# A change to a kernel

A Trainium2 kernel in raw Bass. Each change is traced through the code before it is run; then its result is given, and at the end why.

## The reference

~~~python
import numpy as np
import jax
import jax.numpy as jnp
def _softmax(x, axis=-1):
    return jax.nn.softmax(x, axis=axis)
def _gelu(x):
    return jax.nn.gelu(x, approximate=True)
def _silu(x):
    return jax.nn.silu(x)
def _sigmoid(x):
    return jax.nn.sigmoid(x)
def _layernorm(x, axis=-1, eps=1e-05):
    m = jnp.mean(x, axis=axis, keepdims=True)
    v = jnp.var(x, axis=axis, keepdims=True)
    return (x - m) / jnp.sqrt(v + eps)
def _scatter_add(tgt, idx, src, axis=0):
    return tgt.at[idx].add(src)
def _segment_sum(src, seg, n):
    return jax.ops.segment_sum(src, seg, n)
kernel_name = 'mk_seq_preln_d1_jaxref_r4_3fe075'
def setup_inputs(seed: int=0):
    np.random.seed(seed)
    _w = jnp.asarray
    def _L0_attn_setup():
        import math
        import jax, jax.numpy as jnp
        import numpy as np
        HIDDEN = 256
        NUM_HEADS = 16
        NUM_QUERIES = 2
        NUM_Q_HEADS = NUM_HEADS * NUM_QUERIES
        HEAD_DIM = 64
        Q_DIM = NUM_Q_HEADS * HEAD_DIM
        KV_DIM = NUM_HEADS * HEAD_DIM
        BATCH, SEQ = (4, 256)
        def _alibi_slopes(num_heads: int) -> np.ndarray:
            closest_pow2 = 2 ** int(math.floor(math.log2(num_heads)))
            base = 2.0 ** (-2.0 ** (-(math.log2(closest_pow2) - 3)))
            powers = np.arange(1, closest_pow2 + 1, dtype=np.float32)
            slopes = base ** powers
            if closest_pow2 != num_heads:
                extra_base = 2.0 ** (-2.0 ** (-(math.log2(2 * closest_pow2) - 3)))
                extra_powers = np.arange(1, 2 * (num_heads - closest_pow2) + 1, 2, dtype=np.float32)
                slopes = np.concatenate([slopes, extra_base ** extra_powers])
            return slopes[:num_heads].astype(np.float32)
        ALIBI_SLOPES = jnp.asarray(_alibi_slopes(NUM_Q_HEADS))
        key = jax.random.key(seed)
        k1, k2, k3 = jax.random.split(key, 3)
        inputs = jax.random.normal(k1, (BATCH, SEQ, HIDDEN), dtype=jnp.float32)
        W_qkv = jax.random.normal(k2, (HIDDEN, Q_DIM + 2 * KV_DIM), dtype=jnp.float32) * (1.0 / math.sqrt(HIDDEN))
        W_out = jax.random.normal(k3, (Q_DIM, HIDDEN), dtype=jnp.float32) * (1.0 / math.sqrt(Q_DIM))
        return {'inputs': inputs, 'W_qkv': W_qkv, 'W_out': W_out}
    _L0_attn_in = _L0_attn_setup()
    def _L0_ffn_setup():
        import jax, jax.numpy as jnp
        import numpy as np
        D_MODEL, D_FF, RANK = (256, 1024, 64)
        B, S = (4, 1024)
        key = jax.random.key(seed)
        ks = jax.random.split(key, 7)
        return {'x': jax.random.normal(ks[0], (B, S, D_MODEL), dtype=jnp.float32), 'U1': jax.random.normal(ks[1], (D_MODEL, RANK), dtype=jnp.float32) * 0.02, 'V1': jax.random.normal(ks[2], (RANK, D_FF), dtype=jnp.float32) * 0.02, 'b1': jnp.zeros((D_FF,), dtype=jnp.float32), 'U2': jax.random.normal(ks[3], (D_FF, RANK), dtype=jnp.float32) * 0.02, 'V2': jax.random.normal(ks[4], (RANK, D_MODEL), dtype=jnp.float32) * 0.02, 'b2': jnp.zeros((D_MODEL,), dtype=jnp.float32)}
    _L0_ffn_in = _L0_ffn_setup()
    _d = {'L0_attn_inputs': _L0_attn_in['inputs'], 'L0_attn_W_qkv': _L0_attn_in['W_qkv'], 'L0_attn_W_out': _L0_attn_in['W_out'], 'L0_ffn_U1': _L0_ffn_in['U1'], 'L0_ffn_V1': _L0_ffn_in['V1'], 'L0_ffn_b1': _L0_ffn_in['b1'], 'L0_ffn_U2': _L0_ffn_in['U2'], 'L0_ffn_V2': _L0_ffn_in['V2'], 'L0_ffn_b2': _L0_ffn_in['b2']}
    _x0 = _d['L0_attn_inputs']
    _d['L0_attn_inputs'] = jax.random.normal(jax.random.fold_in(jax.random.key(seed), 1), (16, 512, 256), dtype=_x0.dtype)
    del _x0
    return _d
def reference(L0_attn_inputs, L0_attn_W_qkv, L0_attn_W_out, L0_ffn_U1, L0_ffn_V1, L0_ffn_b1, L0_ffn_U2, L0_ffn_V2, L0_ffn_b2):
    def _L0_attn_ref(inputs, W_qkv, W_out):
        import math
        import jax, jax.numpy as jnp
        import numpy as np
        HIDDEN = 256
        NUM_HEADS = 16
        NUM_QUERIES = 2
        NUM_Q_HEADS = NUM_HEADS * NUM_QUERIES
        HEAD_DIM = 64
        Q_DIM = NUM_Q_HEADS * HEAD_DIM
        KV_DIM = NUM_HEADS * HEAD_DIM
        BATCH, SEQ = (4, 256)
        def _alibi_slopes(num_heads: int) -> np.ndarray:
            closest_pow2 = 2 ** int(math.floor(math.log2(num_heads)))
            base = 2.0 ** (-2.0 ** (-(math.log2(closest_pow2) - 3)))
            powers = np.arange(1, closest_pow2 + 1, dtype=np.float32)
            slopes = base ** powers
            if closest_pow2 != num_heads:
                extra_base = 2.0 ** (-2.0 ** (-(math.log2(2 * closest_pow2) - 3)))
                extra_powers = np.arange(1, 2 * (num_heads - closest_pow2) + 1, 2, dtype=np.float32)
                slopes = np.concatenate([slopes, extra_base ** extra_powers])
            return slopes[:num_heads].astype(np.float32)
        ALIBI_SLOPES = jnp.asarray(_alibi_slopes(NUM_Q_HEADS))
        B, S, _ = inputs.shape
        qkv = inputs @ W_qkv
        q = qkv[..., :Q_DIM].reshape(B, S, NUM_Q_HEADS, HEAD_DIM).transpose(0, 2, 1, 3)
        k = qkv[..., Q_DIM:Q_DIM + KV_DIM].reshape(B, S, NUM_HEADS, HEAD_DIM).transpose(0, 2, 1, 3)
        v = qkv[..., Q_DIM + KV_DIM:].reshape(B, S, NUM_HEADS, HEAD_DIM).transpose(0, 2, 1, 3)
        k = jnp.repeat(k, NUM_QUERIES, axis=1)
        v = jnp.repeat(v, NUM_QUERIES, axis=1)
        pos = jnp.arange(S)
        rel = (pos[None, :] - pos[:, None]).astype(jnp.float32)
        bias = ALIBI_SLOPES[:, None, None] * rel[None, :, :]
        scores = jnp.einsum('bhqd,bhkd->bhqk', q, k) / math.sqrt(HEAD_DIM)
        scores = scores + bias[None]
        causal = pos[:, None] >= pos[None, :]
        scores = jnp.where(causal[None, None], scores, -jnp.inf)
        attn = jax.nn.softmax(scores, axis=-1)
        out = jnp.einsum('bhqk,bhkd->bhqd', attn, v)
        out = out.transpose(0, 2, 1, 3).reshape(B, S, Q_DIM)
        return out @ W_out
    def _L0_ffn_ref(x, U1, V1, b1, U2, V2, b2):
        import jax, jax.numpy as jnp
        import numpy as np
        D_MODEL, D_FF, RANK = (256, 1024, 64)
        B, S = (4, 1024)
        P = jnp.einsum('bsd,dr->bsr', x, U1)
        H = jax.nn.gelu(jnp.einsum('bsr,rf->bsf', P, V1) + b1)
        Q = jnp.einsum('bsf,fr->bsr', H, U2)
        return jnp.einsum('bsr,rd->bsd', Q, V2) + b2
    x = L0_attn_inputs
    x = x + _L0_attn_ref(_layernorm(x, axis=-1), L0_attn_W_qkv, L0_attn_W_out)
    x = x + _L0_ffn_ref(_layernorm(x, axis=-1), L0_ffn_U1, L0_ffn_V1, L0_ffn_b1, L0_ffn_U2, L0_ffn_V2, L0_ffn_b2)
    return x
_drawn_inputs = setup_inputs
def setup_inputs(seed=0):
    import zlib
    import numpy as np
    out = dict(_drawn_inputs(seed))
    spreads = {'L0_ffn_b1': (0.0, 0.8), 'L0_ffn_b2': (0.0, 0.8)}
    factors = {'L0_ffn_U1': 8.0, 'L0_ffn_V1': 8.0, 'L0_ffn_U2': 8.0, 'L0_ffn_V2': 8.0}
    for name, (base, spread) in spreads.items():
        noise = np.random.default_rng([zlib.crc32(name.encode()), seed]).standard_normal(out[name].shape)
        drawn = base * np.exp(spread * noise) if base else spread * noise
        out[name] = jnp.asarray(drawn.astype(out[name].dtype))
    for name, factor in factors.items():
        out[name] = (out[name] * factor).astype(out[name].dtype)
    return out
~~~

## The kernel

This version passes the check below. Parts that the changes do not touch are left out, as marked.

~~~python
from contextlib import ExitStack
import concourse.bass as bass
from concourse import mybir
F32 = mybir.dt.float32
F16 = mybir.dt.float16
BF16 = mybir.dt.bfloat16
ALU = mybir.AluOpType
ACT = mybir.ActivationFunctionType
P = 128
D = 256
DC = D // P
S = 512
T = S // P
HD = 64
KV = 16
QD = 2 * KV * HD
KD = KV * HD
FF = 1024
FC = FF // P
RANK = 64
RING = 8
SEG = 5
AUG = 10
AUG0, MAX0 = 64, 96
ATT = 7
EPS = 1e-5
W_SCALE, WO_SCALE, FFN_SCALE = 16.0, 32.0, 8.0
Q_OUT = 1.0 / (W_SCALE * 8.0)
KV_OUT = 1.0 / W_SCALE
SCORE_BLOCKS = [[(0, 0, 0, 512)], [(1, 0, 0, 512)],
                [(0, 1, 0, 384), (0, 3, 384, 128)], [(1, 1, 0, 384), (1, 3, 384, 128)],
                [(0, 2, 0, 256), (1, 2, 256, 256)]]
P_AT = {(h, kt): (n, off) for n, blocks in enumerate(SCORE_BLOCKS) for h, kt, off, _ in blocks}
MAX_BLOCKS = [[(0, 3, 0)], [(0, 2, 0), (0, 0, 384)], [(0, 1, 0), (1, 1, 256)],
              [(1, 3, 0)], [(1, 2, 0), (1, 0, 384)]]
K_DMAS, Q_DMAS = 6, 4
MAX_SEG, K_SEG, V_SEG, O_SEG = 2, 0, 4, 4
OUT_RING, OUT_GROUP, OUT_LAG, OUT_SEG = 8, 4, 12, 4
X_LOAD = 1
ST1_AT = {(4 + t, 2): t for t in range(T)}
AG1_AT = {(4 + t, 3): t for t in range(T)}
VE1_AT, RS1_AT, NMR1_AT = (7, 4), (8, 2), (8, 4)
LN1_AT = {(9 + t, 3): t for t in range(T)}
RSTD2_AT = {(9 + t, 0): t for t in range(T)}
LN2_AT = {(9 + t, 2): t for t in range(T)}
LN2_T_AT = {(9 + t, 3): t for t in range(T)}
U1_AT = {(9 + t, 4): t for t in range(T)}
H_PAIRS = {(13, 1): 0, (15, 1): 1, (1, 1): 2, (3, 1): 3}
SPLIT_PAIRS = {(13, 2): 0, (15, 2): 1, (1, 2): 2, (3, 2): 3}
U2_PAIRS = {(14, 3): 0, (0, 3): 1, (2, 3): 2, (4, 3): 3}
END_H_PAIRS = {(13, 1): 0, (14, 1): 1, (15, 1): 2, (0, 1): 3}
END_SPLIT_PAIRS = {(13, 2): 0, (14, 2): 1, (15, 2): 2, (0, 2): 3}
END_U2_PAIRS = {(14, 3): 0, (15, 3): 1, (0, 3): 2, (1, 3): 3}
QF_AT, Y_AT, STORE_AT = (5, 0), (5, 3), 5
X_PAIRS = {(15, 3): 0, (15, 4): 1}
def before(s, n, lag):
    return divmod(SEG * s + n - lag, SEG)
def q_segment(s):
    return 2 if s % 2 else 1
def q_lag(s):
    return 1
def k_lag(s):
    return 1
def v_lag(s):
    return 1 if s >= 8 else 0
SKIP_BANK = (6, 7)
def projection_order():
# ... lines 68 to 95 left out
BANKS = 3
PROJ = {use: k % BANKS for k, use in enumerate(projection_order())}
MULTIPLES = (1, 2, 4, 8, 16, 32, 64, 80, 128, 192)
FREE = 1
FIRST, MID, LAST, TAIL = "first", "mid", "last", "tail"
def steps(mode):
    return range(STORE_AT + 1) if mode == TAIL else range(KV)
class Count:
    def __init__(self, i, regs=None, times=1, plus=0):
        self.i, self.regs, self.times, self.plus = i, regs, times, plus
    def __add__(self, n):
        return Count(self.i, self.regs, self.times, self.plus + n)
    __radd__ = __add__
    def __sub__(self, n):
        return self + -n
    def __mul__(self, n):
        return Count(self.i, self.regs, self.times * n, self.plus * n)
    __rmul__ = __mul__
    def __gt__(self, n):
        return bool(self.regs) or self.value() > n
    def value(self):
        return self.i * self.times + self.plus
def out_use(s):
    return (s - OUT_LAG) % KV // OUT_GROUP, (s - OUT_LAG) % KV % OUT_GROUP
def out_before(i, s):
    kv = s - ATT - 1
    return 16 * i + (kv - OUT_RING) // OUT_GROUP * OUT_GROUP + OUT_GROUP
def out_in(mode, s):
    return mode in (FIRST, MID) if s >= OUT_LAG else mode in (MID, LAST)
def in_stage(mode, s, lag):
    return s >= lag if mode == FIRST else s < lag if mode == LAST else mode == MID
def layer(nc, x, w_qkv, w_out, u1, v1, b1, u2, v2, b2, k_aug, q_aug, ident_d, ident_b_d, causal_d, out):
    B = x.shape[0]
    ctx = ExitStack()
    with ctx:
        def sb(name, shape, dt):
            return ctx.enter_context(nc.sbuf_tensor(name, shape, dt))
        def psum(name):
            return ctx.enter_context(nc.psum_tensor(name, [P, 512], F32))
        def sem(name):
            return ctx.enter_context(nc.semaphore(name))
# ... lines 137 to 144 left out
        ident = sb("ident", [P, P], F32)
        ident_b = sb("ident_bf16", [P, P], BF16)
        causal = sb("causal", [P, S], BF16)
        nhalf = sb("nhalf", [P, T], F32)
        qab = sb("q_operands", [P, 2, RING, 2, S], F16)
# ... lines 150 to 155 left out
        v_lo = sb("v_lo", [P, T, KV, HD], F16)
        p_f = sb("p_f32", [P, 3, 512], F32)
        p_hi = sb("p_hi", [P, 2, SEG, 512], F16)
        p_lo = sb("p_lo", [P, 2, SEG, 512], F16)
# ... lines 160 to 191 left out
        proj_bank = [psum(f"proj{b}") for b in range(BANKS)]
        w_in = [sem(f"w_in{n}") for n in range(4)]
        ident_in, const_in, split_hi, split_done, set_done = sem("ident_in"), sem("const_in"), sem("split_hi"), sem("split_done"), sem("set_done")
        zeroed, qaug_in, x_in, k_rows = sem("zeroed"), sem("qaug_in"), sem("x_in"), sem("k_rows_set")
        xres_in, y_out = [sem(f"xres_in{t}") for t in range(T)], sem("y_out")
        qdup_in = [sem(f"qdup_in{r}") for r in range(RING)]
        kdup_in = [sem(f"kdup_in{r}") for r in range(RING // 2)]
        kaug_in = [sem(f"kaug_in{r}") for r in range(RING // 2)]
        m_in = [sem("m_in0"), sem("m_in1")]
        ot_in = [sem("ot_in0"), sem("ot_in1")]
        pe_scores, pe_max, pe_av, pe_m = sem("pe_scores"), sem("pe_max"), sem("pe_av"), sem("pe_m")
        pe_ln1, pe_ln2, pe_q, pe_k, pe_v = sem("pe_ln1"), sem("pe_ln2"), sem("pe_q"), sem("pe_k"), sem("pe_v")
        pe_op, pe_pp, pe_h, pe_u2, pe_y = sem("pe_op"), sem("pe_pp"), sem("pe_h"), sem("pe_u2"), sem("pe_y")
        hi_q, hi_k, hi_v, hi_o, hi_m = sem("hi_q"), sem("hi_k"), sem("hi_v"), sem("hi_o"), sem("hi_m")
        hi_ln1, hi_ln2, hi_pp, hi_qf = sem("hi_ln1"), sem("hi_ln2"), sem("hi_pp"), sem("hi_qf")
        exp_done, hi_p, lo_p = sem("exp_done"), sem("hi_p"), sem("lo_p")
        gelu_done, hi_h, lo_h = sem("gelu_done"), sem("hi_h"), sem("lo_h")
        u_acc = sem("ffn_q_sum_done")
        max_done, lo_q, lo_k, lo_v, lo_o, lo_m = sem("max_done"), sem("lo_q"), sem("lo_k"), sem("lo_v"), sem("lo_o"), sem("lo_m")
        lo_ln1, lo_ln2, lo_pp, lo_qf = sem("lo_ln1"), sem("lo_ln2"), sem("lo_pp"), sem("lo_qf")
        recip_done, o_done, y_done, b2_done = sem("recip_done"), sem("o_done"), sem("y_done"), sem("b2_done")
        st1, ag1, ve1, rs1, xn_done = sem("ln1_stats"), sem("ln1_aggr"), sem("ln1_veps"), sem("ln1_rstd"), sem("ln1_done")
        nm1 = sem("ln1_neg_mean_rstd")
        acc_done, st2, ag2, ve2, rs2, x2n_done = sem("acc_done"), sem("ln2_stats"), sem("ln2_aggr"), sem("ln2_veps"), sem("ln2_rstd"), sem("ln2_done")
        gate = sem("gate")
        block = ctx.enter_context(nc.Block())
        def at(count):
            if not isinstance(count, Count):
                return count
            if not count.regs:
                return count.value()
            if not count.plus:
                return count.regs[count.times]
            count.regs["eng"].reg_add(count.regs["target"], count.regs[count.times], count.plus)
            return count.regs["target"]
        def max_place(s, n):
            return max_bank[(SEG * s + n) % 2], 2
        def iterations(name, eng, body):
            body(Count(0), FIRST)
            for i in range(1, B):
                body(Count(i), MID)
            body(Count(B), LAST)
            body(Count(B + 1), TAIL)
        def ffn_batch(i, s):
            return i - 1 if s >= 8 else i - 2
        def ffn_in(i, s):
            return 0 <= ffn_batch(i, s).value() < B
        def at_end(f):
            return f.value() == B - 1
        def h_pairs(i, s):
            return {} if not ffn_in(i, s) else END_H_PAIRS if at_end(ffn_batch(i, s)) else H_PAIRS
        def split_pairs(i, s):
            return {} if not ffn_in(i, s) else END_SPLIT_PAIRS if at_end(ffn_batch(i, s)) else SPLIT_PAIRS
        def u2_pairs(i, s):
            return {} if not ffn_in(i, s) else END_U2_PAIRS if at_end(ffn_batch(i, s)) else U2_PAIRS
        def h_place(f, c):
            return max_bank[c % 2] if at_end(f) else proj_bank[PROJ["h", c]]
        def u_place(f, pair):
            return score_bank[pair % 2] if at_end(f) else proj_bank[PROJ["u", pair]]
        def out_place(mode, s):
            if mode == LAST and s >= OUT_LAG - T:
                return (max_bank + score_bank)[out_use(s)[1]]
            return proj_bank[PROJ["out", s]]
        def x_src(b):
            return x[b].rearrange("(t p) d -> p t d", p=P)
        @block.sync
        def _(sp):
# ... lines 259 to 275 left out
            sp.dma_start(small[:, 1792:1792 + DC * RANK].rearrange("p (c r) -> p c r", r=RANK),
                         u1.rearrange("(c p) r -> p c r", p=P)).then_inc(w_in[3], 16)
            sp.dma_start(causal[:, :], causal_d).then_inc(const_in, 16)
            sp.dma_start(ident_b[:, :], ident_b_d).then_inc(const_in, 16)
            sp.dma_start(b1c[:, :], b1).then_inc(const_in, 16)
            sp.dma_start(b2b[:, :], b2.rearrange("(o d) -> o d", o=1).to_broadcast([P, D])).then_inc(const_in, 16)
# ... lines 282 to 284 left out
            def body(i, mode):
                for s in steps(mode):
                    g = i * KV + s
                    if mode in (FIRST, MID):
                        if s % 2 == 1:
                            r0 = (s - 1) % RING
                            if SEG * (i * KV + s - 7) > 0:
                                sp.wait_ge(pe_scores, at(SEG * (i * KV + s - 7)))
                            sp.dma_start(kb[AUG0:AUG0 + AUG, r0:r0 + 2, :],
                                         k_aug[:, s - 1:s + 1, :]).then_inc(kaug_in[r0 // 2], 16)
                            sp.wait_ge(hi_k, at(i * (KV // 2) + (s + 1) // 2))
                            for j in range(2):
                                mine = ks[0][j * HD:(j + 1) * HD, :]
                                sp.dma_start(kb[0:HD, r0 + j, :], mine).then_inc(kdup_in[r0 // 2], 16)
                                sp.dma_start(ka[HD:P, r0 + j, :], mine).then_inc(kdup_in[r0 // 2], 16)
                            sp.wait_ge(lo_k, at(i * (KV // 2) + (s + 1) // 2))
                            for j in range(2):
                                sp.dma_start(ka[0:HD, r0 + j, :], ks[1][j * HD:(j + 1) * HD, :]).then_inc(kdup_in[r0 // 2], 16)
                    if in_stage(mode, s, ATT + 2):
                        slot, kv = (s - 1) % 2, (s - ATT - 2) % KV
                        sp.wait_ge(lo_o, at(g - ATT - 1))
                        sp.sem_inc(gate, 1)
                        sp.dma_start_transpose(ot[:, kv % OUT_RING, :, :].rearrange("p a (t q) -> p (a t) q", q=P),
                                               o_hl[:, slot, :, :].rearrange("p a q -> p (a q)")).then_inc(ot_in[slot], 16)
                    if s % 4 == 2 and in_stage(mode, s, 6):
                        gr = i * 4 + (s - 6) // 4
                        sp.wait_ge(lo_m, at(gr + 1))
                        r0 = (s - 6) % RING
                        for part in range(2):
                            sp.dma_start(qb[MAX0 + part:MAX0 + part + 1, r0:r0 + 4, :, :].rearrange("o a b (t q) -> o (a b t) q", q=P),
                                         mt[part][:, :]).then_inc(m_in[(s - 6) // 4 % 2], 16)
                    if mode in (FIRST, MID):
                        r = s % RING
                        if s % 2 == 0 and SEG * (i * KV + s - 7) > 0:
                            sp.wait_ge(pe_scores, at(SEG * (i * KV + s - 7)))
                            sp.sem_inc(gate, 1)
                        sp.wait_ge(hi_q, at(g + 1))
                        for h in range(2):
                            mine = qs[0][h * HD:(h + 1) * HD, s % 2, :]
                            sp.dma_start(qab[0:HD, :, r, h, :], mine.unsqueeze(1).to_broadcast([HD, 2, S])).then_inc(qdup_in[r], 16)
                        sp.wait_ge(lo_q, at(g + 1))
                        for h in range(2):
                            sp.dma_start(qa[HD:P, r, h, :], qs[1][h * HD:(h + 1) * HD, s % 2, :]).then_inc(qdup_in[r], 16)
                    if s in range(OUT_LAG - 2, OUT_LAG + 2) and mode in (FIRST, MID):
                        t = s - (OUT_LAG - 2)
                        if 16 * i + t - 3 > 0:
                            sp.wait_ge(acc_done, at(16 * i + t - 3))
                        sp.dma_start(xacc[:, t, :], x_src(i.value())[:, t, :]).then_inc(xres_in[t], 16)
                    if s == X_LOAD and mode in (FIRST, MID):
                        sp.wait_ge(pe_ln1, at(2 * (i + 1)))
                        sp.dma_start(xt[:, :, :], x_src((i + 1).value() % B)).then_inc(x_in, 16)
                    if s == STORE_AT and ffn_in(i, s):
                        done = ffn_batch(i, s)
                        sp.wait_ge(y_done, at(2 * (done + 1) + FREE))
                        sp.dma_start(out[done.value()].rearrange("(t p) d -> p t d", p=P), x2[:, :, :]).then_inc(y_out, 16)
# ... lines 340 to 343 left out
        def _(pe):
# ... lines 345 to 347 left out
            pe.sem_inc(pe_y, FREE)
            def mm(out_ap, lhs, rhs, start, stop):
                return nc.tensor.matmul(out_ap, lhs, rhs, start=start, stop=stop, skip_group_check=True)
            def split_mm(out_ap, lhs, rhs, first=True, last=True):
                mm(out_ap, lhs[1], rhs[0], first, False)
                mm(out_ap, lhs[0], rhs[1], False, False)
                return mm(out_ap, lhs[0], rhs[0], False, last)
            pe.wait_ge(ident_in, 16)
            def transpose_x(b, pair):
                bank = proj_bank[PROJ["x", pair]]
                if pair == 0:
                    pe.wait_ge(xn_done, at(T * (b + 1)))
                for c in range(DC):
                    for t in range(2):
                        col = (c * 2 + t) * P
                        last = nc.tensor.transpose(bank[:, col:col + P], xt[:, 2 * pair + t, c * P:(c + 1) * P], ident[:, :])
                last.then_inc(pe_ln1, 1)
# ... lines 365 to 368 left out
            def body(i, mode):
                def next_proj(use, semaphore, count):
                    b = PROJ[use]
                    if b in proj_free:
                        read, times = proj_free[b]
                        pe.wait_ge(read, at(times))
                    proj_free[b] = (semaphore, count)
                    return proj_bank[b]
                def scores(s, n):
                    a = i * KV + s - ATT
                    r = (s - ATT) % RING
                    if n == 0:
                        if (s - ATT) % 4 == 0:
                            q4 = (s - ATT) // 4
                            pe.wait_ge(m_in[q4 % 2], at(32 * (2 * i + q4 // 2 + 1)))
                    if SEG * a + n - 1 > 0:
                        pe.wait_ge(exp_done, at(SEG * a + n - 1))
                    bank = score_bank[(SEG * s + n) % 2]
                    for h, kt, off, width in SCORE_BLOCKS[n]:
                        keys = slice(kt * P, (kt + 1) * P)
                        o = bank[:, off:off + width]
                        mm(o, ka[:, r, keys], qa[:, r, h, kt * P:S], True, False)
                        mm(o[:, 0:P], causal[:, S - P:S], ident_b[:, :], False, False)
                        last = mm(o, kb[:, r, keys], qb[:, r, h, kt * P:S], False, True)
                    last.then_inc(pe_scores, 1)
                def max_scores(s, n):
                    g = i * KV + s - 2
                    r = (s - 2) % RING
                    if n == 0:
                        use = 2 * i + (s - 2) // RING + 1
                        pe.wait_ge(qdup_in[r], at(Q_DMAS * 16 * use))
                        if s % 2 == 0:
                            pe.wait_ge(kdup_in[r // 2], at(K_DMAS * 16 * use))
                            pe.wait_ge(kaug_in[r // 2], at(16 * use))
                    bank, back = max_place(s, n)
                    if SEG * g + n + 1 - back > 0:
                        pe.wait_ge(max_done, at(SEG * g + n + 1 - back))
                    for h, qt, off in MAX_BLOCKS[n]:
                        width = (qt + 1) * P
                        last = mm(bank[:, off:off + width], qb[0:MAX0, r, h, qt * P:(qt + 1) * P],
                                  kb[0:MAX0, r, 0:width], True, True)
                    last.then_inc(pe_max, 1)
                def transpose_max(s):
                    gr = i * 4 + (s - 6) // 4
                    bank = next_proj(("max", s), lo_m, gr + 1)
                    pe.wait_ge(max_done, at(4 * SEG * (gr + 1)))
                    nc.tensor.transpose(bank[0:8 * T, 0:P], mcol[:, (s - 6) // 4 % 2, :, :].rearrange("p c t -> p (c t)"),
                                        ident[:, :]).then_inc(pe_m, 1)
                def attend(s, h):
                    a = i * KV + s - ATT - 1
                    kv, slot = (s - ATT - 1) % KV, (s - 1) % 2
                    if h == 0:
                        pe.wait_ge(lo_p, at(SEG * (a + 1)))
                        if kv % 8 == 0:
                            pe.wait_ge(lo_v, at(i * 8 + (4 if kv == 0 else 0)))
                    if 2 * a + h > 0:
                        pe.wait_ge(o_done, at(2 * a + h))
                    first = True
                    for qt in range(T):
                        for kt in range(qt + 1):
                            n, off = P_AT[h, kt]
                            cols = slice(off + (qt - kt) * P, off + (qt - kt + 1) * P)
                            o = o_bank[:, qt * (HD + 1):(qt + 1) * (HD + 1)]
                            mm(o, p_lo[:, slot, n, cols], v_hi[:, kt, kv, :], kt == 0, False)
                            mm(o[:, 0:HD], p_hi[:, slot, n, cols], v_lo[:, kt, kv, :], False, False)
                            last = mm(o, p_hi[:, slot, n, cols], v_hi[:, kt, kv, :], False, kt == qt)
                    last.then_inc(pe_av, 1)
                def project(bank, col, semaphore):
                    for c in range(DC):
                        last = split_mm(bank[:, :], [w[:, c, col:col + P] for w in wqkv],
                                        [v[:, c, :] for v in xnt], c == 0, c == DC - 1)
                    last.then_inc(semaphore, 1)
                def project_v(s):
                    t, half = s % 8, s // 8
                    bank = next_proj(("v", s), lo_v, i * 8 + half * 4 + t + 1)
                    col = QD + KD + half * 512
                    for c in range(DC):
                        last = split_mm(bank[:, :], [v[:, c, t * P:(t + 1) * P] for v in xnt],
                                        [w[:, c, col:col + 512] for w in wqkv], c == 0, c == DC - 1)
                    last.then_inc(pe_v, 1)
                def project_out(s):
                    group, t = out_use(s)
                    bank = next_proj(("out", s), acc_done, 16 * i + s - OUT_LAG + 1)
                    if t == 0:
                        for slot in range(2):
                            pe.wait_ge(ot_in[slot], at(16 * (8 * i + (s - OUT_LAG) // 2 + 2)))
                    for k in range(OUT_GROUP):
                        kv = OUT_GROUP * group + k
                        last = split_mm(bank[:, 0:D], [ot[:, kv % OUT_RING, part, t * P:(t + 1) * P] for part in range(2)],
                                        [w[:, kv, :] for w in wo], k == 0, k == OUT_GROUP - 1)
                    last.then_inc(pe_op, 1)
                def project_out_end():
                    pe.wait_ge(max_done, SEG * KV * B)
                    pe.wait_ge(exp_done, SEG * KV * B)
                    pe.wait_ge(ot_in[0], 16 * 8 * B)
                    pe.wait_ge(ot_in[1], 16 * (8 * B - 1))
# ... lines 465 to 474 left out
                def transpose_x2(t):
                    u = (i - 1) * 4 + t
                    bank = next_proj(("ln2", t), lo_ln2, u + 1)
                    pe.wait_ge(x2n_done, at(u + 1))
                    for c in range(DC):
                        last = nc.tensor.transpose(bank[:, c * P:(c + 1) * P], x2n[:, c * P:(c + 1) * P], ident[:, :])
                    last.then_inc(pe_ln2, 1)
                def ffn_p(t):
                    u = (i - 1) * 4 + t
                    bank = next_proj(("p", t), lo_pp, u + 1)
                    pe.wait_ge(lo_ln2, at(u + 1))
                    for c in range(DC):
                        last = split_mm(bank[0:RANK, 0:P], [w[:, c, :] for w in u1s],
                                        [v[:, c, :] for v in x2nt], c == 0, c == DC - 1)
                    last.then_inc(pe_pp, 1)
                def ffn_h(f, pair):
                    for c in (2 * pair, 2 * pair + 1):
# ... lines 492 to 501 left out
                        mm(bank[:, :], v1s[1][:, c * P:(c + 1) * P], pp[:, :], True, False)
                        mm(bank[:, :], v1s[0][:, c * P:(c + 1) * P], pp[:, :], False, True).then_inc(pe_h, 1)
                def ffn_u2(f, pair):
                    if at_end(f):
# ... lines 506 to 512 left out
                    for c in (2 * pair, 2 * pair + 1):
                        pe.wait_ge(hi_h, at(f * FC + c + 1))
                        mm(bank[:, :], u2s[:, c, :], h_hi[:, c % 2, :], c % 2 == 0, False)
                        pe.wait_ge(lo_h, at(f * FC + c + 1 + FREE))
                        mm(bank[:, :], u2s[:, c, :], h_lo[:, c % 2, :], False, c % 2 == 1).then_inc(pe_u2, 1)
                def ffn_y(f, pair):
                    bank = next_proj(("y", pair), y_done, 2 * f + pair + 1 + FREE)
                    if pair == 0:
                        pe.wait_ge(lo_qf, at(f + 1 + FREE))
                    for t in range(2):
                        tok = slice((2 * pair + t) * P, (2 * pair + t + 1) * P)
                        last = split_mm(bank[:, t * D:(t + 1) * D], [qf_hi[:, tok], qf_lo[:, tok]],
                                        [v[:, :] for v in v2s])
                    last.then_inc(pe_y, 1)
                for s in steps(mode):
# ... lines 528 to 534 left out
                    for n in range(SEG):
# ... lines 536 to 539 left out
                        if n == MAX_SEG and s % 4 == 2 and in_stage(mode, s, 6):
                            transpose_max(s)
                        if in_stage(mode, s, 2):
                            max_scores(s, n)
                        if (s, n) in X_PAIRS and mode in (FIRST, MID):
# ... lines 545 to 554 left out
                        if n == q_segment(s) and mode in (FIRST, MID):
                            if s == 0:
                                pe.wait_ge(lo_ln1, at(2 * (i + 1)))
                            project(next_proj(("q", s), lo_q, i * KV + s + 1), s * P, pe_q)
                        if n in (1, 3) and in_stage(mode, s, ATT + 1):
                            attend(s, n // 2)
                        if (s, n) in LN2_T_AT and mode != FIRST:
# ... lines 562 to 573 left out
        def _(act):
            def copy(out_ap, in_ap, scale=1.0):
                return nc.scalar.activation(out_ap, in_ap, ACT.Copy, scale=scale)
# ... lines 577 to 580 left out
            def high_x(b, pair):
                act.wait_ge(pe_ln1, at(2 * b + pair + 1))
                copy(xnt[0][:, :, pair * 256:(pair + 1) * 256],
                     proj_bank[PROJ["x", pair]][:, :].rearrange("p (c q) -> p c q", c=DC)).then_inc(hi_ln1, 1)
# ... lines 585 to 596 left out
                 FFN_SCALE).then_inc(split_hi, 1)
            act.wait_ge(const_in, 64)
            def body(i, mode):
                def proj(*use):
                    return proj_bank[PROJ[use]]
                def exponentiate(s, n):
                    count = SEG * (i * KV + s - ATT) + n
                    act.wait_ge(pe_scores, at(count + 1))
                    back = 2 if s == 0 and n < 2 else 3
                    if count - back + 1 > 0:
                        act.wait_ge(lo_p, at(count - back + 1))
                    k = SEG * s + n
                    nc.scalar.activation(p_f[:, k % 3, :], score_bank[k % 2][:, :], ACT.Exp).then_inc(exp_done, 1)
                def high_p(s, n):
                    a = i * KV + s - ATT
                    act.wait_ge(exp_done, at(SEG * a + n + 1))
                    if n == 0:
                        if 2 * (a - 1) > 0:
                            act.wait_ge(pe_av, at(2 * (a - 1)))
                    k = (SEG * s + n) % (SEG * KV)
                    copy(p_hi[:, s % 2, n, :], p_f[:, k % 3, :]).then_inc(hi_p, 1)
                def high_k(s):
                    act.wait_ge(pe_k, at(i * (KV // 2) + (s + 1) // 2))
                    landed = K_DMAS * 16 * (2 * i + (s - 3) // RING + 1)
                    if landed > 0:
                        act.wait_ge(kdup_in[(s - 3) % RING // 2], at(landed))
                    copy(ks[0][:, :], proj("k", s)[:, :], KV_OUT).then_inc(hi_k, 1)
                def high_q(s):
                    g = i * KV + s
                    act.wait_ge(pe_q, at(g + 1))
                    landed = Q_DMAS * 16 * (2 * i + (s - 2) // RING + 1)
                    if landed > 0:
                        act.wait_ge(qdup_in[(s - 2) % RING], at(landed))
                    copy(qs[0][:, s % 2, :], proj("q", s)[:, :], Q_OUT).then_inc(hi_q, 1)
                for s in steps(mode):
                    g = i * KV + s
                    if mode == FIRST and s == ATT:
                        act.wait_ge(set_done, 1)
                    for n in range(SEG):
                        if n == q_segment(s) + 1 and mode in (FIRST, MID):
                            high_q(s)
                        if n > 0 and in_stage(mode, s, ATT):
                            high_p(s, n - 1)
                        if n == 0 and in_stage(mode, s, ATT + 1):
                            if s > 0:
                                high_p(s - 1, SEG - 1)
                            else:
                                a = i * KV - ATT - 1
                                act.wait_ge(exp_done, at(SEG * (a + 1)))
                                copy(p_hi[:, 1, SEG - 1, :], p_f[:, (SEG * KV - 1) % 3, :]).then_inc(hi_p, 1)
                        if in_stage(mode, s, ATT):
                            exponentiate(s, n)
                        if n == MAX_SEG and s % 4 == 2 and in_stage(mode, s, 6):
                            gr = i * 4 + (s - 6) // 4
                            act.wait_ge(pe_m, at(gr + 1))
                            q4 = (s - 6) // 4 - 1
                            if 32 * (2 * i + q4 // 2 + 1) > 0:
                                act.wait_ge(m_in[q4 % 2], at(32 * (2 * i + q4 // 2 + 1)))
                            copy(mt[0][:, :], proj("max", s)[0:8 * T, 0:P], -1.0).then_inc(hi_m, 1)
                        if n == O_SEG and in_stage(mode, s, ATT + 1):
                            a, slot = g - ATT - 1, s % 2
                            landed = 16 * (8 * i + (s - ATT - 1) // 2)
                            if landed > 0:
                                act.wait_ge(ot_in[slot], at(landed))
# ... lines 661 to 695 left out
                        if n == V_SEG and s % 8 < 4 and mode in (FIRST, MID):
                            t, half = s % 8, s // 8
                            act.wait_ge(pe_v, at(i * 8 + half * 4 + t + 1))
                            if 2 * (i * KV + (0 if half else -8)) > 0:
                                act.wait_ge(pe_av, at(2 * (i * KV + (0 if half else -8))))
                            copy(v_hi[:, t, half * 8:(half + 1) * 8, 0:HD],
                                 proj("v", s)[:, :].rearrange("p (k d) -> p k d", d=HD), KV_OUT).then_inc(hi_v, 1)
# ... lines 703 to 710 left out
        def _(dve):
            def low(out_ap, bank, high, scale):
                return nc.vector.scalar_tensor_tensor(out=out_ap, in0=bank, scalar=scale, in1=high,
                                                      op0=ALU.mult, op1=ALU.subtract)
# ... lines 715 to 754 left out
            def low_x(b, pair):
                dve.wait_ge(hi_ln1, at(2 * b + pair + 1))
                cols = slice(pair * 256, (pair + 1) * 256)
                low(xnt[1][:, :, cols], proj_bank[PROJ["x", pair]][:, :].rearrange("p (c q) -> p c q", c=DC),
                    xnt[0][:, :, cols], 1.0).then_inc(lo_ln1, 1)
# ... lines 760 to 762 left out
            def body(i, mode):
                def proj(*use):
                    return proj_bank[PROJ[use]]
# ... lines 766 to 779 left out
                def add_out(to, s, of):
                    t = out_use(s)[1]
                    nc.vector.scalar_tensor_tensor(out=to[:, t, :], in0=out_place(mode, s)[:, 0:D], scalar=1.0 / WO_SCALE,
                                                   in1=of[:, t, :], op0=ALU.mult, op1=ALU.add).then_inc(acc_done, 1)
                def residual(s):
                    group, t = out_use(s)
                    dve.wait_ge(pe_op, at(16 * i + s - OUT_LAG + 1))
                    if group == 0:
                        dve.wait_ge(xres_in[t], at(16 * (i + 1)))
                        add_out(xacc, s, xacc)
                    elif group < KV // OUT_GROUP - 1:
                        add_out(xacc, s, xacc)
                    else:
                        if t == 0:
                            dve.wait_ge(y_out, at(16 * (i - 1) + FREE))
                        add_out(x2, s, xacc)
                def statistics(s):
                    t = out_use(s)[1]
                    u = (i - 1) * 4 + t
                    dve.wait_ge(acc_done, at(16 * i + s - OUT_LAG + 1))
                    nc.vector.bn_stats(bst2[:, t, :], x2[:, t, :]).then_inc(st2, 1)
                    dve.wait_ge(st2, at(u + 1))
                    dve.sem_inc(gate, 1)
                    nc.vector.bn_aggr(agg2[:, t, :], bst2[:, t, :]).then_inc(ag2, 1)
                    dve.wait_ge(ag2, at(u + 1))
                    nc.vector.tensor_scalar(veps2[:, t:t + 1], agg2[:, t, 1:2], EPS, None, ALU.add).then_inc(ve2, 1)
                def normalise(s, h):
                    a = i * KV + s - ATT - 1
                    dve.wait_ge(pe_av, at(2 * a + h + 1))
                    o = o_bank[:, 0:T * (HD + 1)].rearrange("p (t c) -> p t c", t=T)
                    nc.vector.reciprocal(rden[:, h, :], o[:, :, HD]).then_inc(recip_done, 1)
                    if h == 0:
                        if a > 1:
                            dve.wait_ge(lo_o, at(a - 1))
                    dve.wait_ge(recip_done, at(2 * a + h + 1))
                    nc.vector.tensor_tensor(o_f[:, (s - ATT - 1) % 2, :, h * HD:(h + 1) * HD], o[:, :, 0:HD],
                                            rden[:, h, :].unsqueeze(2).to_broadcast([P, T, HD]),
                                            ALU.mult).then_inc(o_done, 1)
                for s in steps(mode):
                    g = i * KV + s
                    for n in range(SEG):
# ... lines 821 to 867 left out
                        if ffn_in(i, s):
# ... lines 869 to 881 left out
                            if (s, n) == Y_AT:
                                for pair in range(2):
# ... lines 884 to 887 left out
                                    nc.vector.scalar_tensor_tensor(out=rows, in0=proj("y", pair)[:, :].rearrange("p (t d) -> p t d", d=D),
                                                                   scalar=1.0 / FFN_SCALE, in1=rows, op0=ALU.mult,
                                                                   op1=ALU.add).then_inc(y_done, 1)
                        if n in (1, 3) and in_stage(mode, s, ATT + 1):
                            normalise(s, n // 2)
                        if (s, n) in u2_pairs(i, s):
                            f, pair = ffn_batch(i, s), u2_pairs(i, s)[s, n]
                            dve.wait_ge(pe_u2, at(f * FC + 2 * pair + 2))
                            if pair == 0:
                                dve.wait_ge(lo_qf, at(f + FREE))
                                nc.vector.tensor_copy(q_sum[:, :], u_place(f, 0)[:, :]).then_inc(u_acc, 1)
                            else:
                                dve.wait_ge(u_acc, at(f * 4 + pair))
                                nc.vector.tensor_tensor(q_sum[:, :], u_place(f, pair)[:, :], q_sum[:, :],
# ... lines 902 to 927 left out
            iterations("dve", dve, body)
        @block.gpsimd
        def _(pool):
            pool.sem_inc(lo_h, FREE)
            pool.wait_ge(split_done, 1)
            def power1(b):
                pool.wait_ge(ve1, at(b + 1))
                nc.gpsimd.tensor_tensor(rstd[:, :], veps[:, :], nhalf[:, :], ALU.pow).then_inc(rs1, 1)
            power1(0)
            pool.wait_ge(rs1, 1)
            nc.gpsimd.memset(kb[HD:P, :, :].bitcast(F32), 0.0).then_inc(k_rows, 1)
            pool.wait_ge(k_rows, 1)
            nc.gpsimd.memset(kb[MAX0:MAX0 + 2, :, :], 1.0).then_inc(k_rows, 1)
            pool.wait_ge(k_rows, 2)
            pool.wait_ge(split_done, 3)
            nc.gpsimd.memset(qb[HD:P, :, :, :].bitcast(F32), 0.0).then_inc(zeroed, 1)
            pool.wait_ge(zeroed, 1)
            def body(i, mode):
                def low_p(count, slot, n, k):
                    pool.wait_ge(hi_p, at(count + 1))
                    nc.gpsimd.tensor_tensor(p_lo[:, slot, n, :], p_f[:, k % 3, :], p_hi[:, slot, n, :],
                                            ALU.subtract).then_inc(lo_p, 1)
                for s in steps(mode):
                    for n in range(SEG):
                        if n > 0 and in_stage(mode, s, ATT):
                            low_p(SEG * (i * KV + s - ATT) + n - 1, s % 2, n - 1, SEG * s + n - 1)
                        if n == 0 and in_stage(mode, s, ATT + 1):
                            low_p(SEG * (i * KV + s - ATT) - 1, (s - 1) % 2, SEG - 1, (SEG * s - 1) % (SEG * KV))
                        if n == 0 and in_stage(mode, s, ATT + 2):
                            slot = (s - ATT - 2) % 2
                            pool.wait_ge(hi_o, at(i * KV + s - ATT - 1))
                            nc.gpsimd.tensor_tensor(o_hl[:, slot, 1, :], o_f[:, slot, :, :].rearrange("p t c -> p (t c)"),
                                                    o_hl[:, slot, 0, :], ALU.subtract).then_inc(lo_o, 1)
                        if (s, n) == RS1_AT and mode in (FIRST, MID):
                            power1(i + 1)
                        if mode != FIRST:
                            if (s, n) in RSTD2_AT:
                                t = RSTD2_AT[s, n]
                                pool.wait_ge(ve2, at((i - 1) * 4 + t + 1))
                                nc.gpsimd.tensor_tensor(rstd2[:, t:t + 1], veps2[:, t:t + 1], nhalf[:, 0:1],
                                                        ALU.pow).then_inc(rs2, 1)
                            if before(s, n, 1) in LN2_AT:
                                t = LN2_AT[before(s, n, 1)]
                                pool.wait_ge(x2n_done, at((i - 1) * 4 + t + 1))
                                nc.gpsimd.tensor_tensor(x2[:, t, :], x2[:, t, :], b2b[:, :], ALU.add).then_inc(b2_done, 1)
                        if (s, n) in split_pairs(i, s):
                            f, pair = ffn_batch(i, s), split_pairs(i, s)[s, n]
                            for c in (2 * pair, 2 * pair + 1):
                                    pool.wait_ge(hi_h, at(f * FC + c + 1))
                                    nc.gpsimd.tensor_tensor(h_lo[:, c % 2, :], h_f[:, c % 2, :], h_hi[:, c % 2, :],
                                                            ALU.subtract).then_inc(lo_h, 1)
            pool.wait_ge(const_in, 64)
            iterations("pool", pool, body)
_NAMES = ["L0_attn_inputs", "L0_attn_W_qkv", "L0_attn_W_out", "L0_ffn_U1", "L0_ffn_V1", "L0_ffn_b1",
          "L0_ffn_U2", "L0_ffn_V2", "L0_ffn_b2"]
def constants():
# ... lines 984 to 991 left out
    for _ in range(3):
# ... lines 993 to 997 left out
    for h in range(2):
        rows = [parts[0][h::2], np.broadcast_to(-s1[h::2, None], (KV, S)), parts[1][h::2],
                np.broadcast_to(-s2[h::2, None], (KV, S)), parts[2][h::2]]
        for j, row in enumerate(rows):
            k_aug[5 * h + j] = row.astype(np.float16)
            q_aug[5 * h + j, :, h, :] = (pos if j in (1, 3) else np.ones(S)).astype(np.float16)
    ident = np.eye(P, dtype=np.float32)
    causal = np.zeros((P, S), np.float32)
    causal[:, S - P:] = np.where(np.arange(P)[None, :] > np.arange(P)[:, None], np.float32(-1e30), np.float32(0))
    return k_aug, q_aug.reshape(AUG, RING * 2 * S), ident, causal
def kernel(**inputs):
    import ml_dtypes
# ... lines 1010 to 1012 left out
    from concourse.bass_utils import run_bass_kernel_spmd as _run
    nc = _bacc.Bacc("TRN2", target_bir_lowering=False, num_devices=1)
    arrays, args = {}, []
    k_aug, q_aug, ident, causal = constants()
    consts = {"k_aug": k_aug, "q_aug": q_aug, "ident": ident, "ident_b": ident.astype(ml_dtypes.bfloat16), "causal": causal.astype(ml_dtypes.bfloat16)}
    for name, a in [(n, inputs[n]) for n in _NAMES] + list(consts.items()):
        if name == "L0_ffn_b1":
# ... lines 1020 to 1022 left out
        args.append(nc.dram_tensor(f"in_{name}", a.shape, _mybir.dt.from_np(a.dtype), kind="ExternalInput").ap())
    out = nc.dram_tensor("out_0", inputs["L0_attn_inputs"].shape, F32, kind="ExternalOutput").ap()
# ... lines 1025 to 1028 left out
~~~

## The check

Each version is built for the chip and then run in the instruction-level simulator with its race detector on. The run must end, and the outputs must be finite and agree with the reference within bounds. A version can fail by a data race, a semaphore race, a deadlock, NaN or inf, wrong values, a read of memory that it has not written, or a refusal by the build. The simulator fills memory that was never written with NaN and refuses most reads of bytes that still belong to an earlier tile.

## Change 1, to the kernel above

~~~diff
--- before.py
+++ after.py
@@ -31,6 +31,7 @@
                 [(0, 1, 0, 384), (0, 3, 384, 128)], [(1, 1, 0, 384), (1, 3, 384, 128)],
                 [(0, 2, 0, 256), (1, 2, 256, 256)]]
 P_AT = {(h, kt): (n, off) for n, blocks in enumerate(SCORE_BLOCKS) for h, kt, off, _ in blocks}
+DIAGONAL = [[off for _, _, off, _ in blocks] for blocks in SCORE_BLOCKS]
 MAX_BLOCKS = [[(0, 3, 0)], [(0, 2, 0), (0, 0, 384)], [(0, 1, 0), (1, 1, 256)],
               [(1, 3, 0)], [(1, 2, 0), (1, 0, 384)]]
 K_DMAS, Q_DMAS = 6, 4
@@ -204,7 +205,7 @@
         pe_op, pe_pp, pe_h, pe_u2, pe_y = sem("pe_op"), sem("pe_pp"), sem("pe_h"), sem("pe_u2"), sem("pe_y")
         hi_q, hi_k, hi_v, hi_o, hi_m = sem("hi_q"), sem("hi_k"), sem("hi_v"), sem("hi_o"), sem("hi_m")
         hi_ln1, hi_ln2, hi_pp, hi_qf = sem("hi_ln1"), sem("hi_ln2"), sem("hi_pp"), sem("hi_qf")
-        exp_done, hi_p, lo_p = sem("exp_done"), sem("hi_p"), sem("lo_p")
+        exp_done, masked, hi_p, lo_p = sem("exp_done"), sem("masked"), sem("hi_p"), sem("lo_p")
         gelu_done, hi_h, lo_h = sem("gelu_done"), sem("hi_h"), sem("lo_h")
         u_acc = sem("ffn_q_sum_done")
         max_done, lo_q, lo_k, lo_v, lo_o, lo_m = sem("max_done"), sem("lo_q"), sem("lo_k"), sem("lo_v"), sem("lo_o"), sem("lo_m")
@@ -388,7 +389,6 @@
                         keys = slice(kt * P, (kt + 1) * P)
                         o = bank[:, off:off + width]
                         mm(o, ka[:, r, keys], qa[:, r, h, kt * P:S], True, False)
-                        mm(o[:, 0:P], causal[:, S - P:S], ident_b[:, :], False, False)
                         last = mm(o, kb[:, r, keys], qb[:, r, h, kt * P:S], False, True)
                     last.then_inc(pe_scores, 1)
                 def max_scores(s, n):
@@ -609,7 +609,7 @@
                     nc.scalar.activation(p_f[:, k % 3, :], score_bank[k % 2][:, :], ACT.Exp).then_inc(exp_done, 1)
                 def high_p(s, n):
                     a = i * KV + s - ATT
-                    act.wait_ge(exp_done, at(SEG * a + n + 1))
+                    act.wait_ge(masked, at(SEG * a + n + 1))
                     if n == 0:
                         if 2 * (a - 1) > 0:
                             act.wait_ge(pe_av, at(2 * (a - 1)))
@@ -642,7 +642,7 @@
                                 high_p(s - 1, SEG - 1)
                             else:
                                 a = i * KV - ATT - 1
-                                act.wait_ge(exp_done, at(SEG * (a + 1)))
+                                act.wait_ge(masked, at(SEG * (a + 1)))
                                 copy(p_hi[:, 1, SEG - 1, :], p_f[:, (SEG * KV - 1) % 3, :]).then_inc(hi_p, 1)
                         if in_stage(mode, s, ATT):
                             exponentiate(s, n)
@@ -943,12 +943,26 @@
             nc.gpsimd.memset(qb[HD:P, :, :, :].bitcast(F32), 0.0).then_inc(zeroed, 1)
             pool.wait_ge(zeroed, 1)
             def body(i, mode):
+                def mask(s, n):
+                    pool.wait_ge(exp_done, at(SEG * (i * KV + s - ATT) + n + 1))
+                    place = p_f[:, (SEG * s + n) % 3, :]
+                    starts = DIAGONAL[n]
+                    if len(starts) == 1:
+                        diagonal, pattern = place[:, 0:P], [[1, P]]
+                    else:
+                        step = starts[1]
+                        both = place.rearrange("p (b q) -> p b q", q=P)
+                        diagonal, pattern = both[:, 0:step // P + 1:step // P, :], [[0, 2], [1, P]]
+                    nc.gpsimd.affine_select(diagonal, diagonal, pattern, ALU.is_ge, 0.0, base=0,
+                                            channel_multiplier=-1).then_inc(masked, 1)
                 def low_p(count, slot, n, k):
                     pool.wait_ge(hi_p, at(count + 1))
                     nc.gpsimd.tensor_tensor(p_lo[:, slot, n, :], p_f[:, k % 3, :], p_hi[:, slot, n, :],
                                             ALU.subtract).then_inc(lo_p, 1)
                 for s in steps(mode):
                     for n in range(SEG):
+                        if in_stage(mode, s, ATT):
+                            mask(s, n)
                         if n > 0 and in_stage(mode, s, ATT):
                             low_p(SEG * (i * KV + s - ATT) + n - 1, s % 2, n - 1, SEG * s + n - 1)
                         if n == 0 and in_stage(mode, s, ATT + 1):
~~~

### Trace

1. Hunks in order.
 - `DIAGONAL` is added: column offsets of the diagonal squares per segment, i.e. [0], [0], [0,384], [0,384], [0,256].
 - A semaphore `masked` is added.
 - In `scores`, the matmul adding `causal[:, S - P:S]` through `ident_b` to `o[:, 0:P]` of `score_bank` goes.
 - `high_p` waits on `masked` instead of `exp_done`, same number.
 - The iteration-boundary copy to `p_hi[:, 1, SEG - 1, :]` does likewise.
 - The Pool queue gains `mask(s, n)`: an in-place `affine_select` on `p_f`, issued first in each segment.

2. Geometry of the new mask. `mm(o, ka[:, r, keys], qa[:, r, h, kt * P:S])` puts keys on partitions and queries on columns. The removed product gave out[k, q] = causal[q, k], which is -1e30 for k > q. The new value is q - k with base 0 and multiplier -1, kept when >= 0, so k <= q survives. The triangle is the same.

3. Two-block segments. For n = 2, step = 384 and the slice is 0:4:3, squares 0 and 3. For n = 4, step = 256 and the slice is 0:3:2, squares 0 and 2. The pattern [[0,2],[1,P]] restarts q in each. These match `SCORE_BLOCKS`. Single-block segments use columns 0 to 127. All squares are covered.

4. Place. `mask` uses (SEG*s+n) % 3. `exponentiate` writes `p_f[:, k % 3, :]` with k = SEG*s+n. At s=7, n=0: k=35, place 2 on both. At s=15, n=4: k=79, place 1; the boundary copy reads (80-1)%3 = 1. At s=0 of the next trip k=0, place 0, for both. They agree.

5. Operand legality: `p_f` is fp32 in SBUF, written by Pool; GpSimd has no PSUM path but none is used here. The destination is the source, element for element. The Trainium skill does not say more about this instruction.

6. Order of accesses to `p_f`. Could `high_p` read before the zeroing lands? It waits `masked >= SEG*a+n+1`, and `masked` rises once per mask in count order: first wait 1, last 5*16*B. `low_p` waits `hi_p`, which itself waited on `masked`, so Pool's read of its own earlier write passes through semaphores. The reuse of a place by `exponentiate` waits `lo_p >= count-2`, covering the element three back, or two back at s=0, n<2, where the place sequence jumps. Both previous users of the place are finished.

7. Does Pool's new order deadlock? Around count c Pool issues mask(c), then low_p(c-1). ACT issues high_p(c-1), then exp(c). high_p(c-1) needs mask(c-1), which precedes low_p(c-2) on Pool. exp(c) needs low_p(c-3), or low_p(c-2) at the boundary; low_p(c-2) follows mask(c-1), which needs only exp(c-1). At c=0 mask waits for exp_done 1 and exp(0) has no `lo_p` wait. In LAST, s=7, n=0, `in_stage` of ATT is false, so no mask is issued, and low_p takes the last element, already masked. No cycle there.

8. Other Pool work now sits behind mask(s,0): the `lo_o` subtraction at n=0, and `rstd2`. `lo_o` at s feeds the transposing DMA at s, and `project_out(12)` waits for `ot_in` from s=12. The mask needs scores(12,0). A cycle would need `project_out` ahead of `scores(s, 0)` on PE; those call sites are left out and are not guessed at. The SP wait on `lo_o` at s needs exp(s,0), whose `m_in` was issued at an s no later than s-1. Nothing printed closes a cycle.

9. PSUM group: with the middle matmul gone, `o` gets start=True, then a product with start=False over the same width. The removed matmul touched only columns 0:P of the same output and carried no wait or increment. Every column of the 512 is still written (384+128, 256+256).

10. What does Exp now receive in the upper triangle? Previously score - 1e30, giving 0. Now it is q.k/8 + slope*(k-q) - max(q). The rel term in the reference is k - q, positive for future keys. The slopes for 32 heads have base 2^(-1/4) = 0.8409, so head 0 has slope 0.8409.

11. Is the subtracted maximum large enough to cover that? `maxima` is left out. If it took future keys of the diagonal square, row 0's maximum would be near 107 and its true weight exp(-107), which vanishes in the fp16 `p_hi`; the denominator column would then be 0 there and the original would not pass. The [P, S] `causal` table, zero in its first 384 columns, also fits a masked maximum of width up to 512. So the maximum covers k <= q only.

12. Numbers: h=0, kv=0, q=0, k=127. The bias is 0.8409*127 = 106.8. The maximum is the score of key 0, whose bias is 0. The q.k/8 parts have a spread near 1, since the inputs are layer-normed and the weights scaled by 1/16. The argument is about 107 +- 2. fp32 exp overflows above 88.7. So +inf is written to `p_f` in segment 0 of the very first count (s=7 of FIRST), and for k-q of roughly 106 and more in every diagonal square of that head, in every batch. Head 1, slope 0.707, reaches 89.8 and can overflow as well.

13. Does the later select hide it? `affine_select` with fill 0.0 replaces rather than multiplies, so `p_hi`, `p_lo` and the output could be finite if the run goes on. But the inf is an actual result of the Exp instruction, and is read by the next one; the mask comes only after. Nothing clamps the argument between `score_bank` and `ACT.Exp`. The ScalarE table gives exp of large inputs by saturation, which cannot be relied on to be finite.

14. Weighing: geometry, places, counts and ordering hold. The certain event is an infinite intermediate at the first `exponentiate`, data-independent in practice, ahead of any output comparison. The remaining route to a pass is a run that tolerates inf between Exp and the select. The forecast is that non-finite values on the way stop this version.

Verdict before the run: it produces NaN or inf (chance of passing: 19 in 100).

### Result

The version produced NaN or inf.

~~~text
NonfiniteError: dt.float32@scores1_set:[[512, 128], [1, 512]]_acted has 237 nonfinite elements, 0.36163330078125%
~~~

## Trying a fix

Step 12 found this fault. At s=7, n=0 of FIRST, k is 35, so the first `ACT.Exp` reads `score_bank[1]`, evidently the message's `scores1_set`. Its 237 nonfinite elements are 0.3616 % of 128 x 512. Exp needs a bounded argument before the select, and the row's weight must survive.

~~~diff
--- before.py
+++ after.py
@@ -207,4 +207,5 @@
         hi_ln1, hi_ln2, hi_pp, hi_qf = sem("hi_ln1"), sem("hi_ln2"), sem("hi_pp"), sem("hi_qf")
         exp_done, masked, hi_p, lo_p = sem("exp_done"), sem("masked"), sem("hi_p"), sem("lo_p")
+        cleared = sem("cleared")
         gelu_done, hi_h, lo_h = sem("gelu_done"), sem("hi_h"), sem("lo_h")
         u_acc = sem("ffn_q_sum_done")
@@ -607,5 +608,5 @@
                         act.wait_ge(lo_p, at(count - back + 1))
                     k = SEG * s + n
-                    nc.scalar.activation(p_f[:, k % 3, :], score_bank[k % 2][:, :], ACT.Exp).then_inc(exp_done, 1)
+                    nc.scalar.activation(p_f[:, k % 3, :], score_bank[k % 2][:, :], ACT.Exp, scale=0.5).then_inc(exp_done, 1)
                 def high_p(s, n):
                     a = i * KV + s - ATT
@@ -955,5 +956,7 @@
                         diagonal, pattern = both[:, 0:step // P + 1:step // P, :], [[0, 2], [1, P]]
                     nc.gpsimd.affine_select(diagonal, diagonal, pattern, ALU.is_ge, 0.0, base=0,
-                                            channel_multiplier=-1).then_inc(masked, 1)
+                                            channel_multiplier=-1).then_inc(cleared, 1)
+                    pool.wait_ge(cleared, at(SEG * (i * KV + s - ATT) + n + 1))
+                    nc.gpsimd.tensor_tensor(place, place, place, ALU.mult).then_inc(masked, 1)
                 def low_p(count, slot, n, k):
                     pool.wait_ge(hi_p, at(count + 1))
~~~

With `scale=0.5` the argument near 107 becomes about 54, far below 88.7. The select clears future keys, and the square on Pool restores the full weight before `masked` lets `high_p` and `low_p` read it. `cleared` rises once per mask in count order and adds no wait on another engine. Risks are the doubled relative error of Exp, the untried select, and a cycle through left-out PE call sites. Chance of passing: 77 in 100.

The patched version passed the check.

The run confirms that the halved argument keeps Exp finite and that select, square and counts agree with the reference; the patched version was not run on a chip. The patch cures the overflow and keeps the mask on Pool. It gives up some of Exp's accuracy, since squaring roughly doubles its relative error, and adds a 512-column Pool multiply and a same-queue wait per segment before `masked`. The boundary copy is covered, since it waits on `masked` too.

## Why change 1 failed

A later instruction that replaces the result of an Exp does not excuse it from being finite: the message names the result of the Exp itself, not an output of the kernel. Before the change, the `causal` product put -1e30 on future keys inside the PSUM group, so Exp returned 0 there. On a chip, the outputs would likely be right all the same: the infinities lie in squares that the select fills with 0.0. This is not run.

The trace in hindsight. Step 12 decided it, with step 10 for the unmasked argument; both hold.

Step 11 rested on an inference about the left-out `maxima`. The overflow supports it, and so does the pass, because a maximum taken over future keys would leave row 0 of that head no weight in fp16. Step 8 left a cycle through unprinted PE call sites open; the patched version keeps every `mask` call, and makes each one longer, so its pass settles that in the simulator, along with the select's legality and geometry. Step 14's remaining route, a run that tolerates inf before the select, is closed by the failing run.

To carry over. When a causal mask is moved from before an Exp to after it, bound the exponent's argument on the masked side as well, against fp32's limit of about 88.7. The subtracted maximum of the visible keys does not bound it. Here the bound is the steepest ALiBi slope times the largest k−q in the diagonal square, plus the spread of the q.k part.
